# A change to a kernel

A Trainium2 kernel in raw Bass. Each change is traced through the code before it is run; then its result is given, and at the end why.

## The inputs

From the reference program:

~~~python
kernel_name = 'mk_xattn_ffn_d4_seqx_r8_c1eb67'
~~~

The reference program's inputs, by name, type and shape:

~~~text
x: float32 [4, 256, 256]
ctx_2048: float32 [4, 1601, 256]
pos_BxS2: int32 [4, 1601]
itok_BxS_4096_4607: int32 [4, 256]
L0_xattn_W_qkv: float32 [768, 256]
L0_xattn_W_o: float32 [256, 256]
L0_xattn_beta_q: float32 []
L0_xattn_beta_k: float32 []
L0_xattn_gate: float32 []
L0_xattn_log_tau: float32 []
L0_ffn_W1: float32 [8, 256, 512]
L0_ffn_b1: float32 [8, 512]
L0_ffn_W2: float32 [8, 512, 512]
L0_ffn_b2: float32 [8, 512]
L0_ffn_W3: float32 [8, 512, 256]
L0_ffn_b3: float32 [8, 256]
L0_ffn_Wg: float32 [256, 8]
L0_ffn_bg: float32 [8]
L1_xattn_Wq: float32 [2048, 256]
L1_xattn_Wk: float32 [512, 256]
L1_xattn_Wv: float32 [512, 256]
L1_xattn_Wo: float32 [256, 2048]
L1_xattn_q_norm_w: float32 [128]
L1_xattn_k_norm_w: float32 [128]
L1_ffn_weight: float32 [256, 256]
L1_ffn_scale_weight: float32 [256]
L1_ffn_bias: float32 [256]
L2_xattn_q_w: float32 [256, 256]
L2_xattn_q_b: float32 [256]
L2_xattn_k_w: float32 [256, 256]
L2_xattn_k_b: float32 [256]
L2_xattn_v_w: float32 [256, 256]
L2_xattn_v_b: float32 [256]
L2_xattn_k_img_w: float32 [256, 256]
L2_xattn_k_img_b: float32 [256]
L2_xattn_v_img_w: float32 [256, 256]
L2_xattn_v_img_b: float32 [256]
L2_xattn_o_w: float32 [256, 256]
L2_xattn_o_b: float32 [256]
L2_xattn_norm_q_w: float32 [256]
L2_xattn_norm_k_w: float32 [256]
L2_xattn_norm_k_img_w: float32 [256]
L2_ffn_Wg: float32 [256, 8]
L2_ffn_W1: float32 [8, 256, 352]
L2_ffn_W3: float32 [8, 256, 352]
L2_ffn_W2: float32 [8, 352, 256]
L2_ffn_sw1: float32 [256, 352]
L2_ffn_sw3: float32 [256, 352]
L2_ffn_sw2: float32 [352, 256]
L3_xattn_Wq: float32 [256, 2048]
L3_xattn_Wk: float32 [256, 512]
L3_xattn_Wv: float32 [256, 512]
L3_xattn_Wo: float32 [2048, 256]
L3_xattn_q_norm_w: float32 [128]
L3_xattn_k_norm_w: float32 [128]
L3_ffn_w_gate: float32 [256, 8]
L3_ffn_w_gate_up: float32 [8, 256, 256]
L3_ffn_w_down: float32 [8, 128, 256]
L3_ffn_w_sh_gate_up: float32 [256, 1024]
L3_ffn_w_sh_down: float32 [512, 256]
~~~

## The kernel

This version passes the check below. Parts that the changes do not touch are left out, as marked.

~~~python
import itertools
from contextlib import ExitStack
import concourse.bass as bass
import numpy as np
from concourse import mybir
from concourse.alu_op_type import AluOpType as ALU
F32 = mybir.dt.float32
F32R = mybir.dt.float32r
I32 = mybir.dt.int32
U32 = mybir.dt.uint32
ACT = mybir.ActivationFunctionType
AX = mybir.AxisListType
P = 128
B, S, D = 4, 256, 256
CTX = 1601
# ... lines 16 to 19 left out
CTILES = -(-CTX // P)
CLAST = CTX - (CTILES - 1) * P
TOPK_CTX = 54
HALVES = ((0, 0), (0, 1), (1, 0))
def flat2(a):
    return a.rearrange("p a b -> p (a b)")
# ... lines 26 to 40 left out
    def sb(self, name, shape, dt=F32):
        return self.ctx.enter_context(self.nc.sbuf_tensor(f"{self.name}_{name}", shape, dt))
# ... lines 43 to 89 left out
def token_powers(pool, m, name, tiles):
    cols = slice(tiles[0], tiles[-1] + 1)
    pool.wait_ge(m.var_ok, taken_of(name, tiles[0]))
    pool.tensor_tensor(m.rstd[:, 1, cols], m.rstd[:, 0, cols], m.nhalf[:, 0:1].to_broadcast([P, len(tiles)]),
# ... lines 94 to 104 left out
def memory_attention(nc, m, w):
# ... lines 106 to 112 left out
    TURN = [(c, t0, min(t0 + 4, CTILES)) for t0 in range(0, CTILES, 4) for c in range(DC)]
    NT = len(TURN)
    PT = [(t0, min(t0 + 4, CTILES)) for t0 in range(0, CTILES, 4)]
    FULL = (CTILES - 1) * P
# ... lines 117 to 120 left out
    with Stage(nc, "a0") as st:
# ... lines 122 to 125 left out
        rows = [st.sb(f"rows{i}", [P, CTILES, D]) for i in range(3)]
# ... lines 127 to 138 left out
        pt = st.sb("pt", [P, CTILES, S])
# ... lines 140 to 157 left out
        def parts(task):
            kind, k = task
            if kind == "CX":
                c, t0, t1 = TURN[k]
                a, e = t0 * P, min(t1 * P, CTX)
                return [half[:, c, a:e] for half in ct], e - a
            if kind == "NX":
                return [flat2(half[:, :, :]) for half in zt], 512
# ... lines 166 to 171 left out
        def load_first(sp):
            xs = w["x"].rearrange("t (p d) -> p t d", p=P)
            sp.dma_start(m.x[:, 0:QT, :], xs[:, 0:QT, :]).then_inc(x_in, 16)
            for k, (t0, t1) in enumerate(PT[:-1]):
                sp.dma_start(rows[0][:, t0:t1, :], w["ctx"][0, t0 * P:t1 * P, :].rearrange("(t p) d -> p t d", p=P))\
                  .then_inc(first_rows[k], 16)
            sp.dma_start(rows[0][0:CLAST, CTILES - 1, :], w["ctx"][0, FULL:CTX, :]).then_inc(rows_in[0], 16)
# ... lines 179 to 185 left out
        with nc.Block(name="a0_all") as block:
            @block.sync
            def _(sp):
                def load_rows(b):
                    if b >= 3:
                        sp.wait_ge(o_ready, QT * (b - 2))
                    sp.dma_start(rows[b % 3][:, 0:CTILES - 1, :], w["ctx"][b, 0:FULL, :]
                                 .rearrange("(t p) d -> p t d", p=P)).then_inc(rows_in[b], 16)
                    sp.dma_start(rows[b % 3][0:CLAST, CTILES - 1, :], w["ctx"][b, FULL:CTX, :])\
                      .then_inc(rows_in[b], 16)
                def store(b):
                    sp.wait_ge(item_free, number(b, ("CX", NT - 1)) + 1)
                    for half, dst in zip(ct, (m.ctx_hi, m.ctx_lo)):
                        sp.dma_start(dst[b, :, :], flat2(half[:, :, :]).bitcast(F32)).then_inc(ct_out, 16)
# ... lines 200 to 203 left out
                sp.dma_start(m.z_slots.rearrange("(p r) d -> p r d", p=P),
                             m.zero[:, :, :].to_broadcast([P, SLOTS // P, D])).then_inc(m.filled, 16)
# ... lines 206 to 210 left out
            def _(pe):
                def turn(b, task):
# ... lines 213 to 217 left out
                    if kind == "CX":
                        c, t0, t1 = TURN[k]
                        if b:
                            pe.wait_ge(rows_in[b], 32)
                        elif t1 == CTILES:
                            pe.wait_ge(rows_in[0], 16)
                        else:
                            pe.wait_ge(first_rows[t0 // 4], 16)
                        for t in range(t0, t1):
                            r = P if t < CTILES - 1 else CLAST
                            ins = pe.matmul(out[:, (t - t0) * P:(t - t0) * P + r],
                                            rows[b % 3][0:r, t, c * P:(c + 1) * P], m.ident[0:r, 0:r],
                                            start=(t == t0), stop=False, is_transpose=True, skip_group_check=True)
# ... lines 231 to 247 left out
                def rest(b, task):
# ... lines 249 to 252 left out
                    if width % 2:
                        c, t0, _t1 = TURN[task[1]]
                        hi, width = ct[0][:, c, t0 * P:CTXP], width + 1
# ... lines 256 to 287 left out
                def turn_weights(b, q, beside=iter(())):
                    j = QT * b + q
                    pe.wait_ge(mask_ok, j + 1)
                    for k, (t0, t1) in enumerate(PT):
# ... lines 292 to 297 left out
                        for t in range(t0, t1):
                            r = P if t < CTILES - 1 else CLAST
                            ins = pe.transpose(m.ps[0:r, 6 + k % 2, (t - t0) * P:(t - t0 + 1) * P],
                                               expd[:, q, t * P:t * P + r], m.ident[:, :])
                        ins.then_inc(pt_turned, 1)
                def weighted_parts(b, q):
                    pe.wait_ge(pt_ok, len(PT) * (QT * b + q + 1))
                    for o in range(DC):
                        for t in range(CTILES):
                            r = P if t < CTILES - 1 else CLAST
                            ins = pe.matmul(m.ps[:, 6, o * P:(o + 1) * P], rows[b % 3][0:r, t, o * P:(o + 1) * P],
                                            pt[0:r, t, q * P:(q + 1) * P], start=(t == 0), stop=(t == CTILES - 1))
                            if (o, t) == (DC - 1, CTILES - 1):
# ... lines 311 to 315 left out
                def last_weighted():
                    b, q = B - 1, QT - 1
                    for k, (t0, t1) in enumerate(PT):
                        pe.wait_ge(pt_ok, len(PT) * (QT * b + q) + k + 1)
                        for t in range(t0, t1):
                            r = P if t < CTILES - 1 else CLAST
                            for o in range(DC):
                                ins = pe.matmul(last_output[:, o, :], rows[b % 3][0:r, t, o * P:(o + 1) * P],
                                                pt[0:r, t, q * P:(q + 1) * P], start=(t == 0), stop=(t == CTILES - 1))
                        if t1 == CTILES:
# ... lines 326 to 361 left out
            def _(act):
# ... lines 363 to 383 left out
                def keep(b, q):
# ... lines 385 to 388 left out
                    act.activation(raw[b % 2][:, q, 0:CTX], flat2(m.ps[:, 0:4, :])[:, 0:CTX], ACT.Copy).then_inc(raw_ok, 1)
# ... lines 390 to 395 left out
                def take_weights(b, q):
                    j = QT * b + q
                    for k, (t0, t1) in enumerate(PT):
                        r = P if t1 < CTILES else CLAST
                        act.wait_ge(pt_turned, j * len(PT) + k + 1)
                        act.activation(pt[0:r, t0:t1, q * P:(q + 1) * P],
                                       m.ps[0:r, 6 + k % 2, 0:(t1 - t0) * P]
# ... lines 403 to 441 left out
            def _(pool):
# ... lines 443 to 446 left out
                for b in range(B):
                    pool.wait_ge(var_ok, b + 1)
                    pool.tensor_tensor(rstd[:, 1, :], rstd[:, 0, :], m.nhalf[:, 0:1].to_broadcast([P, QT]),
# ... lines 450 to 592 left out
                dve.wait_ge(y_done, QT * (B - 1))
                token_statistics(dve, m, step, EARLY)
                output_low(B - 1, 1)
                add_output(B - 1, 1)
HD = 128
KVH, REP = 4, 4
# ... lines 599 to 609 stand in the diff
        "KV4 KN0 W1", "KV5 QX0", "MX0 KV6 NZ0", "NB0", "KV7", "KX0 KV8", "KN1", "KV9", "KV10", "OX1 KX1", "Y0",
        "KV11 KN2", "Y1", "KV12 W2 NX0",
    ),
}
FIRST_TASKS = {
    True: (
        "GP0 V0 GP1 GP2 GP3 PR0 PX0 RA0 RA1 RA2 GA0 GA1 GA2 GA3 N0 RA3 KV0 RA4 NZ0 KV1 V1 RA5 NX0 KV2 RA6 KV3 RA7 Q0 KV4 Q1 "
        "RA8 RS0 QN0 KV5 KR0 KN0 QN1 KV6 KR1 KX0 KV7 QR0 KN1 KR2 KV8 QR1 KR3 KV9 KX1 KV10 QR2 KV11 KN2 QR3 KR4 KV12 KR5 "
        "QX0 W1 KV13 KX2 KV14 KN3 KR6 QX1 KR7 W0 KX3"
    ),
    False: (
        "N0 V0 KN0 NZ0 QN0 QN1 KV0 NX0 KV1 V1 KV2 KV3 Q0 Q1 KN1 KX0 KV4 KV5 KV6 KV7 KV8 KV9 KV10 KV11 W1 KN2 QX0 "
        "KV12 KX1 KX2 KX3 KN3 W0 QX1"
    ),
}
GROUPS = B * KVH
# ... lines 626 to 630 left out
def wanted(kind, g, i):
# ... lines 632 to 635 left out
    if kind in NEXT_BATCH:
        late = kind == "RS"
        return g % KVH == (KVH - 1 if late else KVH - 2) and g + KVH < GROUPS
# ... lines 639 to 653 left out
def plan_first(rope):
    tasks = [task_of(name, KVH - 1) for name in FIRST_TASKS[rope].split()]
    return [[("W", KVH - 2, i) if kind == "V" else (kind, g, i) for kind, g, i in tasks]]
def grouped_attention(nc, m, name, w, rope):
    tiles = [(t * P, P if t < CTILES - 1 else CLAST, None) for t in range(CTILES)]
    if rope:
        tiles += [(CTX + q * P, P, q) for q in range(QT)]
    KT = len(tiles)
    NK = CTX + (S if rope else 0)
    GQ = REP * S
# ... lines 664 to 670 left out
    RING = VALUE_LAG + 2
    SCORE_BANKS, MAX_BANK = (0, 1), 5
    END_TURN, END_LOW = TURNS + VALUE_LAG - KT + 3, TURNS + SHIFT_LAG
    KB = [(t0, min(t0 + 4, KT)) for t0 in range(0, KT, 4)]
    KEND = [t[0] for t in tiles] + [NK]
    SCALE = HD ** -0.5
    half = HD // 2
    with Stage(nc, name) as st:
# ... lines 679 to 686 left out
        WIDTHS = (DC * 2 * HD, DC * REP * HD, REP * D)
# ... lines 688 to 691 left out
        q_rows = st.sb("q_rows", [P, QT, REP, HD])
        k_sq = st.sb("k_sq", [P, 2, KT])
        k_rstd = st.sb("k_rstd", [P, 2, KT])
        q_sq = st.sb("q_sq", [P, 3, QT * REP])
        square = st.sb("square", [P, 6, HD])
        kt = [st.sb(f"kt{i}", [P, NK], F32R) for i in range(2)]
        qt = [st.sb(f"qt{i}", [P, GQ], F32R) for i in range(2)]
        peak = st.sb("peak", [P, 512])
        negmax = st.sb("negmax", [P, 2, JG], F32R)
        negb = st.sb("negb", [P, 2, 512])
        ring = st.sb("ring", [P, RING, 512])
        rsum = st.sb("rsum", [P, JG])
# ... lines 704 to 716 stand in the diff
                  for k, n in enumerate(WIDTHS)]
        w_out = [st.sem(f"w_out{k}") for k in range(3)]
        norm_in, freq_in, zeroed = [st.sem(n) for n in "norm_in freq_in zeroed".split()]
        ct_in = [st.sem(f"ct_in{i}") for i in range(2)]
        pos_in, rows_ok, angles, tab_ok = [st.sem(n) for n in "pos_in rows_ok angles tab_ok".split()]
        (pre0, pre1, pre2, w_hi, w_lo, dstep, pstep, var_ok, nrstd_ok, z_ok,
         item_ready, item_act, item_free, k_normed, q_scaled, k_ready, q_normed, spread_ok, negb_ok,
         st_ready, kept, peaked, shifted, exp_done, pv_done, o_done) = [st.sem(n) for n in (
             "pre0 pre1 pre2 w_hi w_lo dstep pstep var_ok nrstd_ok z_ok "
             "item_ready item_act item_free k_normed q_scaled k_ready q_normed spread_ok negb_ok "
# ... lines 727 to 742 left out
        def run(label, turns, attend):
# ... lines 744 to 747 left out
            weights = [t for t in flat if t[0] == "W" and (not attend or t[1] < (KVH if t[2] == 2 else KVH - 2))]
            fetches = [t for t in flat if t[0] == "W" and t not in weights]
            splits = {task: i + 1 for i, task in enumerate(weights)}
            normed_k = {task: i + 1 for i, task in enumerate(t for t in flat if t[0] == "KN")}
            rotated_k = {task: i + 1 for i, task in enumerate(t for t in flat if t[0] == "KR" and t[2] % 2)}
            normed_q = {task: i + 1 for i, task in enumerate(t for t in flat if t[0] == "QN")}
            squared = [t for t in flat if t[0] == "KV"]
# ... lines 755 to 760 stand in the diff
            ITEM_BANKS = (2, 3, 4) if attend else (2, 3, 6, 7)
            ZEROED = 4 + (1 if rope else 0)
            def unit_of(g, i):
                return NG * g - 1 if i else NG * g
# ... lines 765 to 770 stand in the diff
            def head_of(g, k):
                return (g + 2) % KVH if k < 2 else g % KVH
            def stores(g, k):
                return sum(1 for _w, h, i in weights if i == k and h < g) + (1 if attend and k < 2 else 0)
            def wait_weights(pe, g, k):
                task = ("W", g - 1, k)
                if task in splits:
# ... lines 778 to 783 left out
            def load_positions(eng, b):
                full = (CTILES - 1) * P
                eng.dma_start(pos_i[0:CTILES - 1, :], w["pos"][b:b + 1, 0:full]
                              .rearrange("a (t p) -> (a t) p", p=P)).then_inc(pos_in, 16)
                eng.dma_start(pos_i[CTILES - 1:CTILES, 0:CLAST], w["pos"][b:b + 1, full:CTX]).then_inc(pos_in, 16)
                eng.dma_start(pos_i[CTILES:KT, :], w["tok"][b:b + 1, :]
                              .rearrange("a (t p) -> (a t) p", p=P)).then_inc(pos_in, 16)
            def staged(g, k):
                if attend:
                    return wf[:, 0:WIDTHS[k]]
                i = 2 * (splits[("W", g, k)] - 1)
                return flat2(ring[:, i:i + 2, :])[:, 0:WIDTHS[k]]
            def turned_keys(g, k, i):
                a0, e0 = KEND[KB[k][0]], KEND[KB[k][1]]
                return kt[i][:, a0:e0], e0 - a0
            with nc.Block(name=label) as block:
                @block.sync
                def _(sp):
# ... lines 802 to 818 left out
                    if not attend:
                        load_weights(KVH - 2, 0)
                        load_context(0, 0)
                        load_weights(KVH - 2, 1)
                        load_context(0, 1)
                        for k in (0, 1):
                            sp.wait_ge(w_lo, splits[("W", KVH - 2, k)])
                            store_weights(KVH - 2, k)
                            load_weights(KVH - 1, k)
# ... lines 828 to 840 left out
                    def KV(g, t):
                        if g % KVH == KVH - 2 and t in (3, CTILES - 1) and g + KVH < GROUPS:
                            sp.wait_ge(item_ready, number[("KV", g, t)] + 1)
                            load_context(g // KVH + 1, 0 if t == 3 else 1)
                    def PR(g, _i):
                        b = g // KVH + 2
# ... lines 847 to 850 left out
                    for k in (0, 1):
                        store_weights(KVH - 1, k)
# ... lines 853 to 860 left out
                def _(pe):
# ... lines 862 to 866 left out
                    def PX(g, _i):
                        out = begin(("PX", g, 0))
                        pe.wait_ge(rows_ok, turn_of_batch(g))
                        pe.transpose(out[:, 0:KT], pos_rows[:, :], m.ident[0:KT, 0:KT]).then_inc(item_ready, 1)
                    def NX(g, i):
                        pe.wait_ge(z_ok, QT * turn_of_batch(g))
# ... lines 873 to 878 left out
                    def KV(g, t):
# ... lines 880 to 883 left out
                        if t in (0, 4) and g % KVH == KVH - 1:
                            pe.wait_ge(ct_in[t // 4], 32 * turn_of_batch(g))
# ... lines 886 to 894 left out
                    def Q(g, q):
# ... lines 896 to 900 left out
                        for c in range(DC):
                            for s, v in HALVES:
                                ins = pe.matmul(out, zt[s][:, c, q * P:(q + 1) * P],
                                                wr[1][v][:, c * REP * HD:(c + 1) * REP * HD],
# ... lines 905 to 907 left out
                    def KX(g, k):
                        out = begin(("KX", g, k))
                        t0, t1 = KB[k]
                        if rope:
                            pe.wait_ge(k_ready, rotated_k[("KR", g, 2 * k + 1)])
                        else:
                            pe.wait_ge(item_free, number[("KV", g, t1 - 1)] + 1)
                        for t in range(t0, t1):
                            at, r, _own = tiles[t]
                            ins = pe.transpose(out[:, at - KEND[t0]:at - KEND[t0] + r],
# ... lines 918 to 933 left out
                    def Y(g, q):
# ... lines 935 to 938 left out
                        for h in range(REP):
                            j = h * QT + q
                            for s, v in HALVES:
                                ins = pe.matmul(out[:, 0:D], ot[s][:, j * P:(j + 1) * P],
                                                wr[2][v][:, h * D:(h + 1) * D],
                                                start=(n == 0), stop=(n == 3 * REP - 1))
# ... lines 945 to 952 left out
                    def NB(g, i):
# ... lines 954 to 958 left out
                        for j in range(JG):
                            ins = pe.matmul(m.ps[:, MAX_BANK, j * P:(j + 1) * P],
                                            negmax[:, u % 2, j:j + 1].to_broadcast([P, P]), m.ident_r[:, :],
# ... lines 962 to 1000 left out
                    def end_products(k):
# ... lines 1002 to 1006 left out
                        for q in range(QT):
                            for n, (h, s, v) in enumerate((h, s, v) for h in range(k * REP // NG, (k + 1) * REP // NG)
                                                          for s, v in HALVES):
                                j = h * QT + q
                                ins = pe.matmul(m.ps[:, q, 0:D], ot[s][:, j * P:(j + 1) * P],
                                                wr[2][v][:, h * D:(h + 1) * D], start=(k == 0 and n == 0),
                                                stop=(k == NG - 1 and n == 3 * REP // NG - 1))
# ... lines 1014 to 1016 left out
                    for n, turn in enumerate(turns):
                        if attend and n < TURNS:
# ... lines 1019 to 1023 left out
                        if attend and 0 <= v < TURNS:
# ... lines 1025 to 1028 left out
                        if attend and n == END_TURN:
                            end_turn(0)
                        if attend and n == END_LOW:
                            end_products(0)
                    if attend:
# ... lines 1034 to 1036 left out
                def _(act):
# ... lines 1038 to 1049 left out
                    def NX(g, i):
                        act.activation(flat2(zt[0][:, :, :]), begin(("NX", g, i)), ACT.Copy).then_inc(item_act, 1)
                    def KV(g, t):
# ... lines 1053 to 1059 left out
                        if attend and g:
# ... lines 1061 to 1063 left out
                    def Q(g, q):
# ... lines 1065 to 1069 left out
                        for h in range(REP):
                            i = q * REP + h
# ... lines 1072 to 1096 left out
                        act.wait_ge(spread_ok, u + 1)
                        if u >= 2:
                            act.wait_ge(shifted, shifts[False][KT * (u - 1) - 1])
                        act.activation(negb[:, u % 2, :], m.ps[:, MAX_BANK, :], ACT.Copy).then_inc(negb_ok, 1)
                    def exp(n):
                        r = tiles[n % KT][1]
# ... lines 1103 to 1113 stand in the diff
                    if not attend:
                        if rope:
                            act.dma_start(invf[:, :], w["inv_freq"].partition_broadcast(P)).then_inc(freq_in, 16)
                            act.wait_ge(zeroed, 1)
                            load_positions(act, 0)
                        act.dma_start(qw[:, :], w["qw"].partition_broadcast(P)).then_inc(norm_in, 16)
# ... lines 1120 to 1122 left out
                    for n, turn in enumerate(turns):
                        if attend and 0 <= n - EXP_LAG < TURNS:
                            exp(n - EXP_LAG)
                        if attend and n < TURNS:
# ... lines 1127 to 1130 left out
                        if attend and n == END_TURN:
                            end_high(0)
                    if attend:
                        end_high(1)
                @block.gpsimd
                def _(pool):
                    step = Step(pool, pstep)
                    def N(g, _i):
                        pool.wait_ge(var_ok, turn_of_batch(g))
                        pool.tensor_tensor(rstd[:, 1, :], rstd[:, 0, :], m.nhalf[:, 0:1].to_broadcast([P, QT]),
                                           ALU.pow).then_inc(nrstd_ok, 1)
                    def KN(g, c):
                        t0, t1 = KB[c]
                        pool.wait_ge(item_act, acted[("KV", g, t1 - 1)])
                        step(pool.tensor_scalar(k_sq[:, 1, t0:t1], k_sq[:, 0, t0:t1], 1.0 / HD, 1e-6, ALU.mult, ALU.add))
                        pool.tensor_tensor(k_rstd[:, (g + 1) % 2, t0:t1], k_sq[:, 1, t0:t1],
                                           m.nhalf[:, 0:1].to_broadcast([P, t1 - t0]), ALU.pow).then_inc(k_normed, 1)
                    def QN(g, q):
                        if q == 0:
                            pool.wait_ge(item_act, acted[("Q", g, QT - 1)])
                            step(pool.tensor_scalar(q_sq[:, 1, :], q_sq[:, 0, :], 1.0 / HD, 1e-6, ALU.mult, ALU.add))
                            step(pool.tensor_tensor(q_sq[:, 2, :], q_sq[:, 1, :],
                                                    m.nhalf[:, 0:1].to_broadcast([P, QT * REP]), ALU.pow))
# ... lines 1154 to 1156 left out
                        pool.tensor_tensor(rows, rows, q_sq[:, 2, q * REP:(q + 1) * REP].unsqueeze(2)
                                           .to_broadcast([P, REP, HD]), ALU.mult).then_inc(q_scaled if rope else q_normed, 1)
                    def products(rows, n, cos, sin):
                        bc = by_cos[:, 0:n * HD].rearrange("p (n i d) -> p n i d", n=n, i=2)
                        bs = by_sin[:, 0:n * HD].rearrange("p (n i d) -> p n i d", n=n, i=2)
                        pool.tensor_tensor(bs, rows, sin, ALU.mult)
                        step(pool.tensor_tensor(bc, rows, cos, ALU.mult))
                    def sums(rows, n, done):
                        bc = by_cos[:, 0:n * HD].rearrange("p (n i d) -> p n i d", n=n, i=2)
                        bs = by_sin[:, 0:n * HD].rearrange("p (n i d) -> p n i d", n=n, i=2)
                        pool.tensor_tensor(rows[:, :, 0, :], bc[:, :, 0, :], bs[:, :, 1, :], ALU.subtract)
                        step(pool.tensor_tensor(rows[:, :, 1, :], bc[:, :, 1, :], bs[:, :, 0, :], ALU.add))
                        pool.engine_nop().then_inc(done, 1)
                    def KR(g, i):
                        c = i // 2
                        t0, t1 = KB[c]
                        n = t1 - t0
                        rows = k_rows[:, t0:t1, :].rearrange("p n (i d) -> p n i d", i=2)
                        if i % 2:
                            sums(rows, n, k_ready)
                            return
# ... lines 1178 to 1185 stand in the diff
                        if i % 2:
                            sums(rows, REP, q_normed)
                            return
# ... lines 1189 to 1196 stand in the diff
                        if t == 0:
                            pool.wait_ge(negb_ok, u + 1)
                        pool.wait_ge(kept, n + 1)
                        pool.tensor_tensor(slot(n)[0:r, :], slot(n)[0:r, :], negb[0:r, u % 2, :], ALU.add)\
                            .then_inc(shifted, 1)
                    def GP(g, j):
# ... lines 1203 to 1208 left out
                    if not attend:
# ... lines 1210 to 1213 left out
                        pool.memset(k_rows[:, CTILES - 1, :], 0.0).then_inc(zeroed, 1)
                        pool.memset(k_sq[:, :, :], 1.0).then_inc(zeroed, 1)
                    does = {"N": N, "KN": KN, "QN": QN, "QR": QR, "GP": GP}
                    if attend:
                        does["KR"] = KR
                    for n, turn in enumerate(turns):
                        s = n - SHIFT_LAG
                        if attend and 0 <= s < TURNS and not by_turn[s]:
# ... lines 1222 to 1225 left out
                    if attend:
                        token_powers(pool, m, "f1" if rope else "f3", EARLY)
                @block.vector
                def _(dve):
# ... lines 1230 to 1253 left out
                    def N(g, _i):
                        if rope:
                            dve.wait_ge(m.added, 2 * TT if attend else 2 * QT)
# ... lines 1257 to 1263 left out
                    def NX(g, i):
                        low(("NX", g, i), flat2(zt[1][:, :, :]), flat2(zt[0][:, :, :]), 512)
                    def KV(g, t):
                        r = tiles[t][1]
                        src = begin(("KV", g, t))
                        if t == 0 and not attend:
# ... lines 1270 to 1272 left out
                    def KR(g, i):
                        c = i // 2
                        t0, t1 = KB[c]
                        n = t1 - t0
                        rows = k_rows[:, t0:t1, :].rearrange("p n (i d) -> p n i d", i=2)
                        bc, bs = (ring[:, RING - 1 - j, 0:n * HD].rearrange("p (n i d) -> p n i d", n=n, i=2)
                                  for j in range(2))
                        if i % 2:
                            dve.tensor_tensor(rows[:, :, 0, :], bc[:, :, 0, :], bs[:, :, 1, :], ALU.subtract)
                            step(dve.tensor_tensor(rows[:, :, 1, :], bc[:, :, 1, :], bs[:, :, 0, :], ALU.add))
                            dve.engine_nop().then_inc(k_ready, 1)
# ... lines 1284 to 1291 stand in the diff
                        dve.tensor_tensor(q_rows[:, q, :, :], src.rearrange("p (h n) -> p h n", h=REP),
                                          qw[:, :].unsqueeze(1).to_broadcast([P, REP, HD]), ALU.mult)\
                           .then_inc(item_free, 1)
                    def KX(g, k):
                        hi, n = turned_keys(g, k, 0)
                        low(("KX", g, k), turned_keys(g, k, 1)[0], hi, n)
                    def QX(g, k):
# ... lines 1299 to 1301 left out
                    def Y(g, q):
                        src = begin(("Y", g, q))
                        x = m.x[:, (g - 1) // KVH * QT + q, :]
# ... lines 1305 to 1317 left out
                    def MX(g, i):
                        src = begin(("MX", g, i)).rearrange("p (j n) -> p j n", j=JG)
                        dve.tensor_reduce(negmax[:, unit_of(g, i) % 2, :].unsqueeze(2), src, AX.X, ALU.max, negate=True)\
# ... lines 1321 to 1328 left out
                    def outputs(u):
# ... lines 1330 to 1332 left out
                        step(dve.reciprocal(rsum[:, :].unsqueeze(2), o[:, :, HD:VW]))
                        dve.tensor_tensor(o_rows[:, G * JG:(G + 1) * JG, :], o[:, :, 0:HD],
                                          rsum[:, :].unsqueeze(2).to_broadcast([P, JG, HD]), ALU.mult)\
                           .then_inc(o_done, 1)
                    def NZ(g, _i):
                        dve.wait_ge(nrstd_ok, turn_of_batch(g))
# ... lines 1339 to 1341 left out
                    def PR(g, _i):
                        dve.wait_ge(pos_in, 48 * turn_of_batch(g))
                        dve.tensor_copy(pos_rows[:, :], pos_i[:, :]).then_inc(rows_ok, 1)
                    def PX(g, _i):
                        src = begin(("PX", g, 0))
                        step(dve.tensor_copy(pos_f[:, :], src[:, 0:KT]))
                        dve.engine_nop().then_inc(item_free, 1)
                    def RA(g, i):
                        c1 = 6.28125
                        c2 = float(np.float32(0.0019353071795864769))
# ... lines 1352 to 1362 stand in the diff
                            step(dve.tensor_scalar(tmp, ang, 1.0 / (2 * np.pi), magic, ALU.mult, ALU.add))
                        if i == 2:
                            step(dve.tensor_scalar(tmp, tmp, -magic, None, ALU.add))
                        if i in (3, 4, 5):
                            step(dve.scalar_tensor_tensor(out=ang, in0=tmp, scalar=-(c1, c2, c3)[i - 3],
                                                          in1=ang, op0=ALU.mult, op1=ALU.add))
                        if i == 6:
                            dve.tensor_scalar(ang, ang, PI, -PI, ALU.min, ALU.max).then_inc(angles, 1)
                        if i == 7:
                            dve.wait_ge(angles, 2 * (turn_of_batch(g) - 1) + 1)
                            step(dve.scalar_tensor_tensor(out=tmp, in0=ang, scalar=-1.0, in1=ang,
                                                          op0=ALU.mult, op1=ALU.min))
                        if i == 8:
                            dve.tensor_scalar(tmp, tmp, np.pi / 2, None, ALU.add).then_inc(angles, 1)
# ... lines 1377 to 1380 left out
                    if not attend:
# ... lines 1382 to 1384 left out
                    if not attend:
                        does["KR"] = KR
                    for n, turn in enumerate(turns):
# ... lines 1388 to 1390 left out
                        if attend and 0 < v < TURNS and v % KT == 0:
                            outputs(v // KT - 1)
                        if attend and n < TURNS and n % KT:
                            highest(n)
                        if attend and 0 <= s < TURNS and by_turn[s]:
# ... lines 1396 to 1399 left out
                        if attend and n == END_LOW:
                            end_low(0)
                            token_statistics(dve, m, step, EARLY)
                    if attend:
# ... lines 1404 to 1433 left out
def gelu_experts(nc, m, w):
# ... lines 1435 to 1445 left out
    with Stage(nc, "f0") as st:
# ... lines 1447 to 1465 left out
        after = st.sb("after", [P, NB, NE])
# ... lines 1467 to 1489 left out
        with nc.Block(name="f0_all") as block:
# ... lines 1491 to 1534 left out
            def _(sp):
# ... lines 1536 to 1540 left out
                sp.dma_start(flat2(gates.wg_f[:, :, :]), w["wg"]).then_inc(gate_in, 16)
# ... lines 1542 to 1554 left out
            def _(pe):
# ... lines 1556 to 1639 left out
                pe.matmul(m.ps[:, 7, 0:TT * NE], m.ones_r[:, :], flat2(upto_r[:, :, :]), start=True, stop=False)
                pe.matmul(m.ps[:, 7, 0:TT * NE], minus_r[:, :], flat2(hot_r[:, :, :]), start=False, stop=True)\
# ... lines 1642 to 1652 left out
            def _(act):
# ... lines 1654 to 1663 left out
                def rows(b):
                    act.wait_ge(t_ready, b + 1)
                    act.activation(flat2(zt[0][:, :, :]), m.ps[:, 6 + b % 2, :], ACT.Copy).then_inc(zt_hi, 1)
# ... lines 1667 to 1678 left out
                act.activation(flat2(z_r[0][:, :, :]), flat2(z[:, :, :]), ACT.Copy).then_inc(z_hi, 1)
# ... lines 1680 to 1705 left out
            def _(dve):
# ... lines 1707 to 1720 left out
                def rows(b):
                    dve.wait_ge(zt_hi, b + 1)
                    dve.tensor_tensor(flat2(zt[1][:, :, :]), m.ps[:, 6 + b % 2, :],
                                      flat2(zt[0][:, :, :]).bitcast(F32), ALU.subtract).then_inc(zt_lo, 1)
# ... lines 1725 to 1736 left out
                def by_expert(a, n):
                    return a.unsqueeze(1).to_broadcast([P, n, NE])
                def each(a):
                    return a.unsqueeze(2).to_broadcast([P, TT, NE])
# ... lines 1741 to 1750 left out
                dve.tensor_tensor(flat2(z_r[1][:, :, :]), flat2(z[:, :, :]), flat2(z_r[0][:, :, :]).bitcast(F32),
# ... lines 1752 to 1754 left out
                step(dve.tensor_tensor(gates.logit[:, :, :], m.ps[:, 4, 0:TT * NE].rearrange("p (t e) -> p t e", e=NE),
                                       gates.bias[:, :].unsqueeze(1).to_broadcast([P, TT, NE]), ALU.add))
# ... lines 1757 to 1792 left out
                step(dve.tensor_tensor(after[:, :, :], block_f[:, :].unsqueeze(2).to_broadcast([P, NB, NE]),
# ... lines 1794 to 1796 left out
                step(dve.tensor_tensor(of_f[:, 1, :], of_f[:, 0, :], lane[:, :].to_broadcast([P, NB]), ALU.add))
# ... lines 1798 to 1840 left out
def silu_experts(nc, m, w, out):
# ... lines 1842 to 1845 left out
    with Stage(nc, "f3") as st:
# ... lines 1847 to 1863 left out
        def products(i):
            return m.ps[:, 2 * (i % 2), :], m.ps[:, 2 * (i % 2) + 1, :]
# ... lines 1866 to 1869 left out
        with nc.Block(name="f3_all") as block:
            @block.sync
            def _(sp):
# ... lines 1873 to 1877 left out
                sp.dma_start(flat2(gates.wg_f[:, :, :]), w["wg"]).then_inc(wg_in, 16)
# ... lines 1879 to 1886 left out
            def _(pe):
# ... lines 1888 to 1894 left out
                def gate_up(u, hf):
# ... lines 1896 to 1901 left out
                    for part, bank in enumerate(products(i)):
# ... lines 1903 to 1946 left out
            def _(act):
# ... lines 1948 to 1956 left out
                def silu(i):
# ... lines 1958 to 1960 left out
                    act.activation(gate[:, i % 2, :], products(i)[0], ACT.Silu).then_inc(silu_done, 1)
# ... lines 1962 to 2001 left out
            def _(dve):
# ... lines 2003 to 2013 left out
                def multiply(i):
# ... lines 2015 to 2017 left out
                    dve.tensor_tensor(full[:, i % 2, :], gate[:, i % 2, :], products(i)[1], ALU.mult)\
                       .then_inc(full_done, 1)
                def each(a):
                    return a.unsqueeze(2).to_broadcast([P, TT, NE])
# ... lines 2022 to 2029 left out
                def choose():
# ... lines 2031 to 2044 left out
                    step(dve.tensor_tensor(top[:, :, 0:2], top[:, :, 0:2],
                                           row[:, 1, :].unsqueeze(2).to_broadcast([P, TT, 2]), ALU.mult))
                    for k in range(2):
                        step(dve.tensor_tensor(gates.hot[:, k, :, :], gates.iota[:, :].unsqueeze(1)
                                               .to_broadcast([P, TT, NE]), each(gates.index_f[:, :, k]), ALU.is_equal))
# ... lines 2050 to 2085 left out
def capacity_experts(nc, m, w):
# ... lines 2087 to 2094 left out
    with Stage(nc, "f2") as st:
# ... lines 2096 to 2133 left out
        def products(i):
            return m.ps[:, 2 * (i % 2), :], m.ps[:, 2 * (i % 2) + 1, :]
        def sent_bank(t):
            return m.ps[:, 4 + t // 2, (t % 2) * D:(t % 2 + 1) * D]
        with nc.Block(name="f2_all") as block:
            @block.sync
            def _(sp):
# ... lines 2141 to 2147 left out
                sp.dma_start(flat2(gates.wg_f[:, :, :]), w["wg"]).then_inc(wg_in, 16)
# ... lines 2149 to 2155 left out
            def _(pe):
# ... lines 2157 to 2163 left out
                def gate_up(u, hf):
# ... lines 2165 to 2170 left out
                    for part, bank in enumerate(products(i)):
# ... lines 2172 to 2207 left out
                def spread_slots():
                    pe.wait_ge(flat_ok, 1)
                    for t in range(TT):
                        ins = pe.matmul(m.ps[:, 4 + t // 4, (t % 4) * P:(t % 4 + 1) * P],
                                        flat[:, 1, t:t + 1].to_broadcast([P, P]), m.ident[:, :], start=True, stop=True)
# ... lines 2213 to 2293 left out
            def _(act):
# ... lines 2295 to 2301 left out
                def silu(i):
# ... lines 2303 to 2306 left out
                    act.activation(gate[0:r, i % 2, :], products(i)[0][0:r, :], ACT.Silu).then_inc(silu_done, 1)
# ... lines 2308 to 2344 left out
                act.activation(xd[:, 0, :], flat2(m.ps[:, 0:2, :]), ACT.Copy).then_inc(xd_ok, 1)
# ... lines 2346 to 2380 left out
            def _(dve):
# ... lines 2382 to 2392 left out
                def multiply(i):
# ... lines 2394 to 2397 left out
                    dve.tensor_tensor(full[0:r, i % 2, :], gate[0:r, i % 2, :], products(i)[1][0:r, :], ALU.mult)\
                       .then_inc(full_done, 1)
                def each(a):
                    return a.unsqueeze(2).to_broadcast([P, TT, NE])
# ... lines 2402 to 2407 left out
                def choose():
# ... lines 2409 to 2420 left out
                    step(dve.tensor_tensor(gates.hot[:, 0, :, :], gates.iota[:, :].unsqueeze(1).to_broadcast([P, TT, NE]),
# ... lines 2422 to 2491 left out
                dve.tensor_copy(flat_b[:, :], flat2(m.ps[:, 4:6, :])).then_inc(fb_ok, 1)
# ... lines 2493 to 2500 left out
                dve.tensor_copy(xd[:, 1, :], flat2(m.ps[:, 2:4, :])).then_inc(xd_ok, 1)
# ... lines 2502 to 2577 left out
def image_text_attention(nc, m, w, linear):
# ... lines 2579 to 2586 left out
    KT = len(tiles)
# ... lines 2588 to 2608 left out
    with Stage(nc, "a2") as st:
# ... lines 2610 to 2685 left out
        with nc.Block(name="a2_all") as block:
            @block.sync
            def _(sp):
                def load_context(b):
                    for i, src in enumerate((m.ctx_hi, m.ctx_lo)):
                        sp.dma_start(flat2(ct[i][:, :, :]).bitcast(F32), src[b, :, :]).then_inc(ct_in, 16)
# ... lines 2692 to 2697 left out
                sp.dma_start(flat2(lin_wf[:, :, :]), linear["w"]).then_inc(lin_in, 16)
# ... lines 2699 to 2880 left out
            def _(act):
# ... lines 2882 to 2884 left out
                def NX(b, i):
                    act.wait_ge(nx_ready, b + 1)
                    act.activation(flat2(zt[0][:, :, :]), slot(("NX", b, i)), ACT.Copy).then_inc(nx_hi, 1)
# ... lines 2888 to 2941 left out
                def OR(b, i):
                    act.wait_ge(or_ready, b + 1)
                    act.activation(flat2(ot[0][:, :, :]), slot(("OR", b, i)), ACT.Copy).then_inc(or_hi, 1)
# ... lines 2945 to 3242 left out
    I = sgu.shape[1] // 2
# ... lines 3244 to 3319 left out
~~~

## The check

Each version is built for the chip and then run in the instruction-level simulator with its race detector on. The run must end, and the outputs must be finite and agree with the reference within bounds. A version can fail by a data race, a semaphore race, a deadlock, NaN or inf, wrong values, a read of memory that it has not written, or a refusal by the build. The simulator fills memory that was never written with NaN and refuses most reads of bytes that still belong to an earlier tile. The race detector takes semaphore waits and drains, with what follows from them, as order. Queue order serves between TensorE's matmuls and transposes, except in the row-tile case below; on another engine it does not order a compute instruction's write after an earlier compute instruction's read, whatever the distance. It also counts as data races, when nothing orders them, two engines on one PSUM bank and 32-partition quadrant, reads included; two matmuls from different row tiles of one tiling mode into one bank and quadrant; and two Pool instructions in which different Q7 cores both read or both write the same 16 partitions, the cores being counted from each operand's start partition. A wait on an engine's compute instruction covers its earlier compute instructions. Most reads of SBUF or PSUM bytes last written under another tensor's name are refused, padding included.

## Change 1, to the kernel above

~~~diff
--- before.py
+++ after.py
@@ -599,11 +599,11 @@
 VW = HD + 1
 GROUP_TURNS = {
     True: (
-        "Y0< KR6< PR0 GP4 GP5 GP6 GP7", "MX1 KR7<", "NB1 KX2< W0< PX0", "Q0 RA0 GA12< GA13<", "Y1< RS0 GA14< GA15<", "KX3<",
-        "Q1", "W2<", "KV0 QN0 GA4 GA5", "KV1 QN1 GA6 GA7", "KV2 QR0", "KV3 QR1 RA1 RA2", "OX0 KN0 QR2", "KV4 QR3", "KV5 KR0",
-        "KV6 W1 KR1 RA3 GP8", "MX0 GP9", "NB0 QX0 GP10", "KV7 RA4 GP11", "KX0 KN1", "KV8 KR2", "KV9 KR3", "KV10 RA5 RA6 GA8",
-        "OX1 N0 GA9", "KV11 GA10", "KX1 KN2 GA11", "KV12 KR4 RA7 GP12", "KV13 KR5 NZ0 GP13", "KV14 RA8 GP14",
-        "QX1 KN3 NX0 GP15",
+        "KR6< PR0 GP4 GP5 GP6 GP7", "MX1 KR7<", "NB1 KX2< W0< PX0", "Q0 RA0", "Y0< RS0", "Y1<", "Q1", "KX3< W2< QN0",
+        "KV0 QN1 GA8<", "KV1 QR0 GA9<", "KV2 QR1 GA10<", "KV3 QR2 RA1 RA2 GA11<", "OX0 KN0 QR3", "KV4 KR0", "KV5 KR1 GP12<",
+        "KV6 W1 RA3 GP13<", "MX0 GP14<", "NB0 QX0 GP15<", "KV7 RA4", "KX0 KN1", "KV8 KR2", "KV9 KR3", "KV10 RA5 RA6 GA4 GA12<",
+        "OX1 N0 GA5 GA13<", "KV11 GA6 GA14<", "KX1 KN2 GA7 GA15<", "KV12 KR4 RA7 GP8", "KV13 KR5 NZ0 GP9", "KV14 RA8 GP10",
+        "QX1 KN3 NX0 GP11",
     ),
     False: (
         "QX1<", "MX1", "NB1 KX2< KN3<", "Q0", "KX3< W0<", "", "Q1", "QN0", "OX0 KV0", "KV1 QN1", "KV2", "KV3 N0",
@@ -704,13 +704,11 @@
         o_rows = st.sb("o_rows", [P, NJ, HD])
         ot = [st.sb(f"ot{i}", [P, NJ * P], F32R) for i in range(2)]
         if rope:
-            cs = st.sb("cs", [P, 2, KT, half])
+            cs = [st.sb(f"cs{i}", [P, 2, KT, half]) for i in range(2)]
             pos_i = st.sb("pos_i", [KT, P], I32)
             pos_rows = st.sb("pos_rows", [KT, P])
             pos_f = st.sb("pos_f", [P, KT])
             invf = st.sb("invf", [P, half])
-            ang_tmp = st.sb("ang_tmp", [P, 2, KT, half])
-            ang, tmp = ang_tmp[:, 0, :, :], ang_tmp[:, 1, :, :]
             by_cos = st.sb("by_cos", [P, 4 * HD])
             by_sin = st.sb("by_sin", [P, 4 * HD])
         kept_w = [[nc.dram_tensor(f"{name}_w{k}{i}", (KVH, P, n), F32, kind="Internal").ap() for i in range(2)]
@@ -755,6 +753,11 @@
             norms = {(t[1] + 1 if attend else t[1]): t for t in flat if t[0] == "NX"}
             def turn_of_batch(g):
                 return g // KVH + 1 if attend else 1
+            def tables_of(g):
+                return cs[((g + 1) // KVH if attend else 0) % 2]
+            def angles_of(g):
+                tables = cs[(g // KVH + 1 if attend else 0) % 2]
+                return tables[:, 1, :, :], tables[:, 0, :, :]
             def tokens_of(g):
                 b = g // KVH + 1 if attend else 0
                 return m.x[:, b * QT:(b + 1) * QT, :]
@@ -765,6 +768,8 @@
             def got(j):
                 if j % 4 < 2:
                     return z[:, j % 2, :]
+                if attend:
+                    return flat2(cs[1][:, j % 2, 0:4, :])
                 return flat2(o_rows[:, 2 * (j % 2):2 * (j % 2) + 2, :])
             def bank(task):
                 return ITEM_BANKS[number[task] % len(ITEM_BANKS)]
@@ -1103,11 +1108,9 @@
                         act.wait_ge(shifted_dve if by_turn[n] else shifted, shifts[by_turn[n]][n])
                         act.activation(slot(n)[0:r, :], slot(n)[0:r, :], ACT.Exp).then_inc(exp_done, 1)
                     def RS(g, _i):
-                        if attend:
-                            act.wait_ge(k_ready, rotated_k[("KR", g - 1, 2 * len(KB) - 1)])
-                        for i, (angle, table) in enumerate(((ang, cs[:, 1, :, :]), (tmp, cs[:, 0, :, :]))):
+                        for i, angle in enumerate(angles_of(g)):
                             act.wait_ge(angles, 2 * (turn_of_batch(g) - 1) + i + 1)
-                            act.activation(table, angle, ACT.Sin).then_inc(tab_ok, 1)
+                            act.activation(angle, angle, ACT.Sin).then_inc(tab_ok, 1)
                     def end_high(k):
                         act.wait_ge(end_turned, k + 1)
                         act.activation(ot[0][:, k * 512:(k + 1) * 512], m.ps[:, 2 + k, :], ACT.Copy).then_inc(end_hi, 1)
@@ -1178,8 +1181,8 @@
                         if g % KVH == KVH - 1:
                             pool.wait_ge(tab_ok, 2 * turn_of_batch(g))
                         pool.wait_ge(item_free, number[("KV", g, t1 - 1)] + 1)
-                        products(rows, n, cs[:, 0, t0:t1, :].unsqueeze(2).to_broadcast([P, n, 2, half]),
-                                 cs[:, 1, t0:t1, :].unsqueeze(2).to_broadcast([P, n, 2, half]))
+                        products(rows, n, tables_of(g)[:, 0, t0:t1, :].unsqueeze(2).to_broadcast([P, n, 2, half]),
+                                 tables_of(g)[:, 1, t0:t1, :].unsqueeze(2).to_broadcast([P, n, 2, half]))
                     def QR(g, i):
                         q = i // 2
                         rows = q_rows[:, q, :, :].rearrange("p n (i d) -> p n i d", i=2)
@@ -1189,8 +1192,8 @@
                         if g % KVH == KVH - 1:
                             pool.wait_ge(tab_ok, 2 * turn_of_batch(g))
                         pool.wait_ge(q_scaled, normed_q[("QN", g, q)])
-                        products(rows, REP, cs[:, 0, CTILES + q, :].unsqueeze(1).unsqueeze(1).to_broadcast([P, REP, 2, half]),
-                                 cs[:, 1, CTILES + q, :].unsqueeze(1).unsqueeze(1).to_broadcast([P, REP, 2, half]))
+                        products(rows, REP, tables_of(g)[:, 0, CTILES + q, :].unsqueeze(1).unsqueeze(1).to_broadcast([P, REP, 2, half]),
+                                 tables_of(g)[:, 1, CTILES + q, :].unsqueeze(1).unsqueeze(1).to_broadcast([P, REP, 2, half]))
                     def shift(n):
                         u, t = divmod(n, KT)
                         r = tiles[t][1]
@@ -1284,8 +1287,8 @@
                             return
                         dve.wait_ge(tab_ok, 2 * turn_of_batch(g))
                         dve.wait_ge(item_free, number[("KV", g, t1 - 1)] + 1)
-                        dve.tensor_tensor(bs, rows, cs[:, 1, t0:t1, :].unsqueeze(2).to_broadcast([P, n, 2, half]), ALU.mult)
-                        step(dve.tensor_tensor(bc, rows, cs[:, 0, t0:t1, :].unsqueeze(2).to_broadcast([P, n, 2, half]),
+                        dve.tensor_tensor(bs, rows, tables_of(g)[:, 1, t0:t1, :].unsqueeze(2).to_broadcast([P, n, 2, half]), ALU.mult)
+                        step(dve.tensor_tensor(bc, rows, tables_of(g)[:, 0, t0:t1, :].unsqueeze(2).to_broadcast([P, n, 2, half]),
                                                ALU.mult))
                     def Q(g, q):
                         src = begin(("Q", g, q))
@@ -1352,11 +1355,12 @@
                         c3 = 2 * np.pi - c1 - c2
                         magic = 12582912.0
                         PI = 3.1415925
+                        ang, tmp = angles_of(g)
                         if i == 0:
                             if not attend:
                                 dve.wait_ge(freq_in, 16)
-                            if turn_of_batch(g) > 1:
-                                dve.wait_ge(tab_ok, 2 * (turn_of_batch(g) - 1))
+                            if attend and g > KVH:
+                                dve.wait_ge(k_ready, rotated_k[("KR", g // KVH * KVH - 2, 2 * len(KB) - 1)])
                             step(dve.tensor_tensor(ang, pos_f[:, :].unsqueeze(2).to_broadcast([P, KT, half]),
                                                    invf[:, :].unsqueeze(1).to_broadcast([P, KT, half]), ALU.mult))
                         if i == 1:
~~~

### Trace

1. Hunks in order.
(a) `GROUP_TURNS[True]` is rewritten: the GP/GA gathers, `Y0<`, `RS0`, `KX3<`, `QN0`, `QN1` and the QR/KR tasks move.
(b) `cs` becomes two tensors; `ang_tmp`, `ang` and `tmp` go.
(c) `tables_of(g)` and `angles_of(g)` are added.
(d) `got(j)` for `j % 4 >= 2` uses `cs[1]` in the attend run.
(e) `RS` loses its `k_ready` wait and applies Sin in place on the angle views.
(f)-(h) Pool `KR`, Pool `QR` and DVE `KR` read `tables_of(g)`.
(i) `RA` takes its views from `angles_of(g)`; its `tab_ok` wait becomes a `k_ready` wait for `g > KVH`.

2. Space and shapes. With rope, KT = 13 + 2 = 15 and half = 64, so one `[P, 2, 15, 64]` fp32 tensor holds 7680 bytes per partition. One is added and `ang_tmp` of the same size leaves, so the sum is unchanged. `flat2(cs[1][:, j % 2, 0:4, :])` is 4 × 64 = 256 = D columns, contiguous, in SBUF. Legal.

3. Which table serves which batch? In the attend run a `KR` or `QR` task with `g` prepares group g + 1. In the first run both helpers give `cs[0]`. In attend, `angles_of(2)` is `cs[(0+1) % 2]` = `cs[1]`. `tables_of(3)` is `cs[(4 // 4) % 2]` = `cs[1]`, while `tables_of(0..2)` is `cs[0]`. At g = 6 the angles go to `cs[0]`, read by `tables_of(7..10)`; at g = 10 to `cs[1]`, read by g = 11..14. View 1 (`ang`) becomes sin and view 0 (`tmp`, the shifted angle) becomes cos, as `products(rows, n, [0], [1])` expects. Indices agree.

4. Is a table rewritten while still read? RA0 at g = 6 waits `rotated_k[("KR", 6 // 4 * 4 - 2, 7)]`, so KR7 of g = 2, which stands behind KR6, the last Pool reader of batch 0's tables in `cs[0]`. At g = 10 it waits for KR7 of g = 6, which stands behind KR6, the last reader of `cs[1]` for g = 3..6. QR of those groups stands earlier in the Pool's queue than `KR7<`, and the wait on the Pool covers earlier instructions. Sin's earlier writes are covered through the Pool's `tab_ok` wait at `g % KVH == KVH - 1`. Closed.

5. Does the gather buffer meet the table? With GP/GA belonging to g = 0, GA12..GA15 carry `<` and fall in the turns of g = 1, while RA0 first writes `cs[1]` at g = 2. The text of `wanted` for GP and GA and the bodies of GP/GA are left out. The visible `N` wait, `m.added` at `2 * TT` before the g = 2 statistics, requires all sixteen GA beforehand, which fits g = 0. Reuse order: GA6 at KV11 precedes GP10 at KV14; GA8< at KV0 precedes GP12< at KV5; GA11< at KV3 precedes GP15< at NB0. No circular order is visible.

6. Other reordered tasks. Q1 now precedes QN0 by one turn and QN1 by two; QN needs both Q items at ACT, which have gone. QR0 follows QN0. KR0 moves to KV4, after KV3, whose release it needs. KX3< follows KR7< and Y1< follows Y0<. Nothing here waits on a later entry of its own queue.

7. The in-place Sin. RA6 ends with `dve.tensor_scalar(ang, ang, PI, -PI, ...).then_inc(angles, 1)`. RA7 then reads `ang` twice: `scalar_tensor_tensor(out=tmp, in0=ang, scalar=-1.0, in1=ang, ...)`. RA8 adds π/2 to `tmp` and gives the second increment. RS waits for `2 * (turn_of_batch(g) - 1) + i + 1`; for i = 0 in the first run that is `angles >= 1`, which RA6 alone satisfies. It then executes `act.activation(angle, angle, ACT.Sin)`, which now writes `ang`. Formerly it wrote `cs[:, 1]`, so a late RA7 read did no harm. What orders this write after RA7's read?

8. The attend run first. RA7 stands at KV12 of g = 2, NZ0 one turn later, NX0 in the last turn; RS0 belongs to g = 3. PE's NX waits `z_ok` for DVE work queued after RA7, and ACT's NX waits for PE's item. So ACT knows RA7 has finished before it reaches RS. There the missing wait is covered by another chain.

9. The first run. `FIRST_TASKS[True]` reads "NZ0 KV1 V1 RA5 NX0 KV2 RA6 KV3 RA7 Q0 KV4 Q1 RA8 RS0". NZ0 now precedes RA7, so NX0 gives ACT nothing about RA7. Between RA7 and RS0, ACT has only Q0, KV4 and Q1. Does one of those bring DVE's progress past RA7?

10. Number the PE items: PX0 = 0, KV0 = 1, KV1 = 2, NX0 = 3, KV2 = 4, KV3 = 5, Q0 = 6, KV4 = 7, Q1 = 8. With `ITEM_BANKS = (2, 3, 6, 7)`, Q0 reuses KV1's bank, KV4 reuses NX0's and Q1 reuses KV2's. A reuse needs DVE's `item_free` for the old item; the latest, KV2's, precedes RA6 in DVE's queue. The weights for Q come from V1, also before RA6, and `zt` low from DVE's NX0. So PE can run up to Q1 while DVE is before RA7. The bodies of `begin` are left out, yet `item_act` from ACT and `item_free` from DVE indicate ACT first and DVE as the releaser, as in NX where DVE subtracts what ACT copied.

11. So ACT reaches RS0 knowing DVE only through `angles >= 1`, which is RA6. KV3 and RA7 come after RA6 on DVE and no printed ACT wait covers them. The second wait, `angles >= 2`, would cover RA7 but stands behind the first Sin. The Trainium skill says that engines run independently and synchronise only through semaphores. Sin's write of `cs[0][:, 1]` and RA7's read of the same bytes are therefore unordered. DVE's own wait in RA7 orders RA7 after RA6, not ACT after RA7.

12. Weighing. The table rotation, the gather buffer and the schedule hold on the printed lines. The race of step 11 lies in the opening rope run, before the attend run. A detector following semaphore order flags it even if RA7 happens to run first; if Sin ran first, RA7 would take the sine for the angle and the cosine table would be wrong, but the race is met first. The remaining doubt is an unseen ACT wait in Q or `begin`. Forecast: a data race on `ang`, between ACT's first in-place Sin and DVE's RA7.

Verdict before the run: it fails with a data race (chance of passing: 17 in 100).

### Result

The version failed with a data race.

~~~text
RaceCondition: Single-core race (core 0)
WRITE(a1_cs0) without proper synchronization with prior op READ(a1_cs0) which is DVE instruction #792, but this WRITE is only synchronized with DVE instructions through #790.
Prior Instruction I-6394 : DVE TensorScalarPtr wait:S[a1_angles]>=1 out=[dt.float32@a1_cs0_set:[[1920, 128], [1, 960]]] in=[dt.float32@a1_cs0_set+960:[[1920, 128], [1, 960]], -1, dt.float32@a1_cs0_set+960:[[1920, 128], [1, 960]]] op0=AluOpType.mult reverse0=False op1=AluOpType.min reverse1=False apply_transpose=False is_tensor_scalar_addr=False is_scalar_tensor_tensor=True is_tensor_tensor_scan=False negate_second_output=False  update:S[a1_dstep]++1
Current Instruction I-6208 : ACT Activation wait:S[a1_angles]>=1 out=[dt.float32@a1_cs0_set+960:[[1920, 128], [1, 960]]] in=[dt.float32@a1_cs0_set+960:[[1920, 128], [1, 960]], 0, 1, 0] func=ActivationFunctionType.Sin  update:S[a1_tab_ok]++1
~~~

## Trying a fix

Step 11 of the trace found this fault. The prior READ, DVE #792 (I-6394), is RA7's `scalar_tensor_tensor`; the current WRITE, I-6208, is ACT's first in-place Sin. Its `S[a1_angles]>=1` reaches DVE only through #790. The Sin needs the batch's second `angles` increment, from RA8.

~~~diff
--- before.py
+++ after.py
@@ -1109,6 +1109,6 @@
                         act.activation(slot(n)[0:r, :], slot(n)[0:r, :], ACT.Exp).then_inc(exp_done, 1)
                     def RS(g, _i):
-                        for i, angle in enumerate(angles_of(g)):
-                            act.wait_ge(angles, 2 * (turn_of_batch(g) - 1) + i + 1)
+                        act.wait_ge(angles, 2 * turn_of_batch(g))
+                        for angle in angles_of(g):
                             act.activation(angle, angle, ACT.Sin).then_inc(tab_ok, 1)
                     def end_high(k):
~~~

RA8 stands after RA7 in the DVE queue, so its increment covers RA7's read of `ang` and the last write of `tmp` before either Sin. No deadlock is visible: ACT's Q0, KV4 and Q1 precede RS0, and RA8 needs nothing from RS. Later `angles` increments come from DVE after those counted. No space is added. The remaining risk is a hidden fault in the attend run, around the left-out gather bodies that share `cs[1]`. Chance of passing: 86 in 100.

The patched version passed the check.

The pass confirms that no other fault the check detects was hidden behind the race; the patched version was not run on a chip. The patch cures the fault. It gives up the overlap of the first Sin with RA7 and RA8, and orders that Sin after RA8's addition too, although RA7's read alone needed it. The edit in `RS` serves both runs, since both use this one function. No hunk was tested alone.

## Why change 1 failed

The rule that decides the case is the check's: a write on one engine must be ordered after an earlier read of the same bytes on another, by semaphore waits or drains and what follows from them. A wait that suffices to read `ang` after RA6 does not suffice to overwrite it while RA7 may still be reading. Before the change these lines were protected by the separate `cs` tensor that Sin wrote.

The Trainium skill's overview likewise says that engines run in parallel and that unsynchronised access to the same memory is a real hazard; on a chip an early Sin would spoil the cosine angles (not run).

The trace in hindsight. The forecast was right. Step 7 found the pair and step 11 decided it. Step 1 errs in a detail that the forecast did not rest on: `RS0` stays in the fifth turn of `GROUP_TURNS[True]`, while `Y1<`, which it does not list, moves from the fifth turn to the sixth.

Rechecked, and they hold: 2 × 15 × 64 × 4 = 7680 bytes in step 2; items 6, 7 and 8 reuse the banks of items 2, 3 and 4 in step 10; the `k_ready` wait at g = 6 names KR7 of g = 2 in step 4.

Step 5 rested on the left-out GP/GA bodies and `wanted`. Step 10 rested on the left-out `begin` and the unseen part of ACT's Q. The failing run settles step 10's doubt: no unseen wait brought ACT as far as RA7. Step 5's gather order is settled for the simulator by the patched version, where it stands. Step 8's cover in the attend run is settled by neither run: the repaired wait orders Sin after RA7 there by itself, and the failing run stopped at the race in the opening run.

To carry over. When a change turns an out-of-place operation into an in-place one, list every other reader that must still see the old source and check that the waits before the write cover each of them, in each run's own task order; a wait that sufficed to read the source may be too early to overwrite it.
